# Four-layer graph network stack with gated update, neighbour search and residuals

A Trainium2 kernel in raw Bass, and a series of changes to it. Each change is traced through the code, then its result is given.

The kernel runs four graph layers and a last aggregation over 4096 nodes, held as eight blocks of 512. `Plan` works out at build time a list of visits, each of which multiplies half a block of the adjacency with one or two layers' operands, and lists the per-block steps that PE, ACT and DVE issue after given visits. SP streams adjacency units through a ring of ten SBUF slots; PE accumulates in four rotating PSUM banks, ACT and DVE split values into high and low parts for the three-product matmuls, and ACT moves sums out of PSUM. Each engine runs its own queue, and counting semaphores such as `used`, `moved`, `mix_full` and `firstlo_ready` order writers and readers. Closest neighbours are then found, weighted and added before the final rows are stored.

## The inputs

The reference program's inputs, by name, type and shape:

~~~text
x: float32 [4096, 128]
adj: float32 [4096, 4096]
L0_gnn_W: float32 [128, 256]
L0_gnn_b: float32 [128]
L1_gnn_W: float32 [128, 128]
L1_gnn_b: float32 [128]
L2_gnn_W_msg: float32 [128, 128]
L2_gnn_b_msg: float32 [128]
L2_gnn_W_ih: float32 [384, 128]
L2_gnn_W_hh: float32 [384, 128]
L2_gnn_b_ih: float32 [384]
L2_gnn_b_hh: float32 [384]
L3_gnn_W1: float32 [128, 128]
L3_gnn_b1: float32 [128]
L3_gnn_W2: float32 [128, 128]
L3_gnn_b2: float32 [128]
~~~

## The kernel

This version passes the check below. Parts that the changes do not touch are left out, as marked.

~~~python
import concourse.bass as bass
from concourse import mybir
from collections import namedtuple
from contextlib import ExitStack
P = 128
N = 4096
BLK = 512
TPB = BLK // P
NB = N // BLK
NT = N // P
UK = 2
HALVES = TPB // UK
UNITS = NB * HALVES
SLOTS = 10
STAGED = 6
BANKS = 4
TOPK = 4
GSLOTS = 8
(IDENT, W_SELF, W_NEIGH, W_L1, W_MSG, W_IR, W_IZ, W_IN, W_HR, W_HZ, W_HN, W_LAP1, W_LAP2,
 ROW_L1, ROW_LAP1, ROW_LAP2) = range(16)
(C_L0, C_MSG, C_IR, C_IZ, C_IN, C_HR, C_HZ, C_HN) = range(8)
PACK = 16 * P + 8
Visit = namedtuple("Visit", "n b u feeds split")
Pending = namedtuple("Pending", "us engine p b name")
SPLIT_US, WHOLE_US = 1.38, 1.73
LEAD = {"PE": 0, "ACT": 4, "DVE": 3}
CHAIN = {
    0: (("ACT", "move_out", 0.3), ("PE", "mix", 2.0), ("ACT", "mix_out", 3.5), ("DVE", "degrees", 5.5),
        ("ACT", "degree_roots", 5.5), ("PE", "natural", 6.5), ("DVE", "residual", 9.5), ("ACT", "roots", 10.5),
        ("DVE", "normalise", 10.5), ("PE", "h_transposes", 13.5), ("ACT", "rectify", 14.0), ("PE", "operand", 15.0),
        ("ACT", "operand_out", 15.5), ("DVE", "operand_rest", 20.0)),
    1: (("DVE", "add_out", 0.3), ("ACT", "move_out", 0.3), ("PE", "natural", 1.8), ("DVE", "l1_rows", 3.5),
        ("ACT", "squares", 6.0), ("DVE", "square_floor", 7.5), ("ACT", "norms", 8.0), ("DVE", "residual", 9.5),
        ("ACT", "roots", 12.5), ("DVE", "normalise", 12.5), ("PE", "h_transposes", 15.3), ("ACT", "rectify", 17.3),
        ("PE", "operand", 18.0), ("ACT", "operand_out", 19.3), ("DVE", "operand_rest", 19.8)),
    2: (("DVE", "add_out", 0.3), ("ACT", "move_out", 4.5), ("PE", "gates_rz", 5.8), ("ACT", "sigmoids", 9.5),
        ("PE", "gates_n", 10.0), ("DVE", "reset", 12.5), ("ACT", "candidate", 15.5), ("DVE", "update", 15.5),
        ("PE", "natural", 21.2), ("DVE", "residual", 23.8), ("ACT", "roots", 26.0), ("DVE", "normalise", 26.0),
        ("PE", "h_transposes", 28.8), ("ACT", "rectify", 28.8), ("PE", "operand", 31.0),
        ("ACT", "operand_out", 33.5), ("DVE", "operand_rest", 35.0)),
    3: (("DVE", "add_out", 0.3), ("ACT", "move_out", 0.3), ("PE", "natural", 1.8), ("DVE", "lap_rows", 3.0),
        ("PE", "z_transposes", 5.5), ("ACT", "z_out", 6.5), ("ACT", "squares", 7.0), ("DVE", "z_rest", 7.2),
        ("DVE", "square_parts", 9.0), ("PE", "square_row", 11.0), ("ACT", "aug_out", 12.0)),
}
STAGGER = {0: 11.0, 1: 16.0, 2: 14.0, 3: 9.0}
OWN_US = {0: 4.0, 1: 1.9, 2: 7.9, 3: 1.8}
FILL = 6
WHOLE_BESIDE_SCANS = tuple(range(UNITS))
WHOLE_LAST = (7, 15)
LAST_US, NEAR_US, NEAR_FIRST = 1.5, 6.1, 9.0
class Plan:
    def __init__(self):
        self.visits, self.due = [], {"PE": {}, "ACT": {}, "DVE": {}}
        self.rank, self.spans, self.at_hand = {}, {}, {}
        self.us, self.begun, self.pending = 0.0, 0.0, []
        left = {(p, b): set(range(NB)) for p in range(4) for b in range(NB)}
        for p in range(4):
            order = list(range(NB)) if p % 2 == 0 else list(range(NB))[::-1]
            newest, early, filled = order[0], 0, 0
            while p and filled < FILL:
                b = order[early]
                early, filled = early + 1, filled + len(left[p, b] - {newest})
                for kb in sorted(left[p, b] - {newest}):
                    self.visit(p, b, kb, left, False)
            for b in order[:early]:
                if newest in left[p, b]:
                    self.visit(p, b, newest, left, False)
                self.finish(p, b)
            for b in order[early:]:
                while left[p, b]:
                    self.visit(p, b, self.next_of(p, b, left), left, p < 3)
                if (p + 1, b, p) in self.spans:
                    self.pending.append(Pending(self.us + (3.8, 0.3, 12.0)[p], "ACT", p + 1, b, "part_out"))
                self.finish(p, b)
        self.rows_end = len(self.visits)
        self.place(0.0, flush=True)
        for n in range(UNITS * NB):
            b, j = n // UNITS, n % UNITS
            u = j if b else (NB - 1 - j // HALVES) * HALVES + j % HALVES
            self.visits.append(Visit(len(self.visits), b, u, (4,), j not in (WHOLE_BESIDE_SCANS, WHOLE_LAST)[b > 0]))
            self.spans.setdefault((4, b, 4), [len(self.visits) - 1, 0])[1] = len(self.visits) - 1
        opened = sorted(self.spans, key=lambda g: (self.spans[g][0], g[0]))
        self.bank = {g: i % BANKS for i, g in enumerate(opened)}
        self.bank_before = {g: opened[i - BANKS] for i, g in enumerate(opened) if i >= BANKS}
        self.near_due = {}
        for t in range(NT):
            at = min(UNITS + int((NEAR_FIRST + NEAR_US * t) / LAST_US), UNITS * NB)
            self.near_due.setdefault(self.rows_end + at, []).append(t)
        self.split_count, n = {}, 0
        for v in self.visits:
            self.split_count[v.n], n = n, n + v.split
        self.moved, self.added = {}, {}
        for at in sorted(self.due["ACT"]):
            for name, p, b in self.due["ACT"][at]:
                if name in ("move_out", "part_out"):
                    self.moved[name, p, b] = len(self.moved) + 1
        for at in sorted(self.due["DVE"]):
            for name, p, b in self.due["DVE"][at]:
                if name == "add_out":
                    self.added[p, b] = len(self.added) + 1
        for b in range(NB):
            self.moved["move_out", 4, b] = len(self.moved) + 1
    def next_of(self, p, b, left):
        now = len(self.visits)
        fresh = [kb for kb in left[p, b] if p == 3 or (p, kb) not in self.rank]
        ready = [kb for kb in left[p, b] if self.at_hand.get((p + 1, kb), now + 1) <= now]
        return min(fresh) if fresh else min(ready, key=lambda kb: self.rank[p, kb]) if ready else \
            min(left[p, b], key=lambda kb: self.rank[p, kb])
    def visit(self, p, b, kb, left, may_share):
        if p and (p, kb) not in self.at_hand:
            self.place(0.0, flush=True)
        share = may_share and kb in left[p + 1, b] and self.at_hand.get((p + 1, kb), 1 << 20) <= len(self.visits)
        feeds = (p, p + 1) if share else (p,)
        for half in range(HALVES):
            n = len(self.visits)
            self.visits.append(Visit(n, b, kb * HALVES + half, feeds, p > 0 or share))
            for q in feeds:
                self.spans.setdefault((q, b, p), [n, n])[1] = n
            self.us += len(feeds) * SPLIT_US if p > 0 or share else WHOLE_US
            self.place(self.us)
        for q in feeds:
            left[q, b].discard(kb)
    def place(self, until, flush=False):
        now, kept = len(self.visits) - 1, []
        for s in sorted(self.pending):
            if s.us <= until or flush:
                at = now if flush else now + LEAD[s.engine]
                at = max(at, max(self.due[s.engine], default=0))
                self.due[s.engine].setdefault(at, []).append((s.name, s.p, s.b))
                if s.name == "operand_rest":
                    self.at_hand[s.p + 1, s.b] = at + 1
            else:
                kept.append(s)
        self.pending = kept
    def finish(self, p, b):
        self.rank[p, b] = sum(1 for q, _ in self.rank if q == p)
        begin = max(self.us, self.begun + STAGGER[p]) if self.rank[p, b] else self.us
        self.begun = begin
        for engine, name, after in CHAIN[p]:
            if name in ("add_out", "move_out"):
                if p in (0, 2) and name == "move_out" or (name == "add_out") == ((p, b, p - 1) in self.spans):
                    self.pending.append(Pending(self.us + after, engine, p, b, name))
            else:
                self.pending.append(Pending(begin + after, engine, p, b, name))
        self.us += OWN_US[p]
PLAN = Plan()
class Steps:
    def __init__(self, eng, sem):
        self.eng, self.sem, self.n = eng, sem, 0
    def add(self, ins):
        ins.then_inc(self.sem, 1)
        self.n += 1
    def settle(self):
        self.eng.wait_ge(self.sem, self.n)
def gnn_stack(nc, x_in, at_in, pack_in, scaled_rows, out):
    fp32, bf16, u32, r32 = mybir.dt.float32, mybir.dt.bfloat16, mybir.dt.uint32, mybir.dt.float32r
    ALU, ACT = mybir.AluOpType, mybir.ActivationFunctionType
    ctx = ExitStack()
    with ctx:
        def sb(name, shape, dt=fp32):
            return ctx.enter_context(nc.sbuf_tensor(name, shape, dt))
        def sem(name):
            return ctx.enter_context(nc.semaphore(name))
        place = [(nc.sbuf_base + 31) // 32 * 32]
        def at(name, shape, dt, offset):
            return nc.alloc_sbuf_tensor_at(name, shape, dt, offset=offset)
        def take(name, kib):
            place[0] += kib * 1024
            ctx.enter_context(nc.sbuf_tensor(name, [P, kib * 256], fp32))
            return place[0] - kib * 1024
# ... lines 171 to 186 left out
        X = sb("X", [P, NB, TPB, P])
# ... lines 188 to 226 left out
        ps = ctx.enter_context(nc.psum_tensor("ps", [P, 8, BLK], fp32))
        TB, GB, AUX = 4, 5, 6
# ... lines 229 to 240 left out
        first_scaled, first_ready, firsthi_ready, firstlo_ready = (
            sem("first_scaled"), sem("first_ready"), sem("firsthi_ready"), sem("firstlo_ready"))
        mix_full, mixed = sem("mix_full"), sem("mixed")
        nat_full = sem("nat_full")
        stats_ready, std_ready, hn_ready = sem("stats_ready"), sem("std_ready"), sem("hn_ready")
# ... lines 246 to 279 left out
        def _(sp):
            def load_x(b):
                sp.dma_start(X[:, b, :, :], x_in[:, b, :, :]).then_inc(x_loaded[b], 16)
            def load_unit(v):
                s = v.n % SLOTS
                if v.n >= SLOTS:
                    sp.wait_ge(used, v.n - SLOTS + 1)
                    if v.n - SLOTS < NB * UNITS:
                        sp.wait_ge(summed, v.n - SLOTS + 1)
                sp.dma_start(ring[:, s, :, :], at_in[v.b, v.u, :, :, :]).then_inc(at_loaded[s], 16)
            def send(b):
                sp.wait_ge(x_final, b + 1)
                sp.dma_start(out[b, :, :, :], X[:, b, :, :]).then_inc(out_stored, 16)
            sent = 0
            load_x(0)
            load_unit(PLAN.visits[0])
            sp.dma_start(pack[:, 0:3 * P], pack_in[:, 0:3 * P]).then_inc(pack_loaded, 16)
            load_x(1)
            for v in PLAN.visits[1:NB - 2]:
                load_unit(v)
                load_x(v.n + 1)
            load_x(NB - 1)
            sp.dma_start(pack[:, 3 * P:PACK], pack_in[:, 3 * P:PACK]).then_inc(rest_loaded, 16)
            for v in PLAN.visits[NB - 2:SLOTS]:
                load_unit(v)
            for v in PLAN.visits[SLOTS:]:
                load_unit(v)
                for t in PLAN.near_due.get(v.n - SLOTS - 2, ()):
                    if t % TPB == TPB - 1:
                        send(t // TPB)
                        sent += 1
            for b in range(sent, NB):
                send(b)
            sp.wait_ge(out_stored, 16 * NB)
        @block.tensor
        def _(pe):
            mm = nc.tensor.matmul
            def begin(q, b, p):
                g = (q, b, p)
                if g in PLAN.bank_before:
                    r, c, at_p = PLAN.bank_before[g]
                    if r > at_p:
                        pe.wait_ge(moved, PLAN.moved["part_out", r, c])
                    elif (r, c) in PLAN.added:
                        pe.wait_ge(added, PLAN.added[r, c])
                    else:
                        pe.wait_ge(moved, PLAN.moved["move_out", r, c])
            def operand_of(v, q, p):
                kb = v.u // HALVES
                if q == 0 and v.split:
                    pe.wait_ge(firstlo_ready, kb + 1)
                elif q == 0:
                    pe.wait_ge(first_ready, kb + 1)
                elif q < 4:
                    pe.wait_ge(g_ready, nth_h(q - 1, kb) - NB)
                elif v.b == 0:
                    pe.wait_ge(lastlo_ready if v.split else last_ready, NB - kb)
                else:
                    pe.wait_ge(lastlo_ready, NB)
            def visit(v):
                p, s, kb = v.feeds[0], v.n % SLOTS, v.u // HALVES
                for q in v.feeds:
                    if PLAN.spans[q, v.b, p][0] == v.n:
                        begin(q, v.b, p)
                    if v.u % HALVES == 0:
                        operand_of(v, q, p)
                if v.split:
                    pe.wait_ge(lower_ready, PLAN.split_count[v.n] + 1)
                else:
                    pe.wait_ge(at_loaded[s], loaded_value(v.n))
                for q in v.feeds:
                    acc, odd = ps[:, PLAN.bank[q, v.b, p], :], 1 if q == 4 else q % 2
                    first, last = PLAN.spans[q, v.b, p]
                    for k in range(UK):
                        t = v.u % HALVES * UK + k
                        start, stop = v.n == first and k == 0, v.n == last and k == UK - 1
                        if v.split:
                            hi, lo = A_hi[:, slot_of(v), k, :], A_lo[:, s, k, :]
                            mm(acc, G_hi[odd][:, kb, t, :], hi, start=start, stop=False)
                            mm(acc, G_hi[odd][:, kb, t, :], lo, start=False, stop=False)
                            done = mm(acc, G_lo[odd][:, kb, t, :], hi, start=False, stop=stop)
                        else:
                            G = G_first if q == 0 else G_last
                            done = mm(acc, G[:, kb, t, :], ring[:, s, k, :], start=start, stop=stop)
                done.then_inc(used, 1)
            def natural(p, b):
                if p == 2:
                    pe.wait_ge(u_ready, nth_in(p, b))
                    if rank[p, b]:
                        pe.wait_ge(raw_ready, rank[p, b])
                    src = cand
                elif p in (0, 4):
                    if p == 0:
                        pe.wait_ge(mixed, nth_in(0, b))
                    else:
                        pe.wait_ge(moved, PLAN.moved["move_out", p, b])
                    src = rows_T[:, (b if p == 4 else rank[p, b]) % 2, :]
                else:
                    if (p, b) in PLAN.added:
                        pe.wait_ge(added, PLAN.added[p, b])
                    else:
                        pe.wait_ge(moved, PLAN.moved["move_out", p, b])
                    src = sums_of(p, b)
                bank = TB
                if p == 4:
                    bank = TB + b % BANKS
                    if b >= BANKS:
                        pe.wait_ge(x_final, b - BANKS + 1)
                elif p == 3 and rank[p, b]:
                    pe.wait_ge(zlo_ready, rank[p, b])
                elif p == 3:
                    pe.wait_ge(raw_ready, NB)
                else:
                    pe.wait_ge(hTs_ready, nth_h(p, b) - 1)
                for n in range(TPB):
                    last = nc.tensor.transpose(ps[:, bank, n * P:(n + 1) * P], src[:, n * P:(n + 1) * P], ident)
                last.then_inc(nat_full, 1)
            def mix(b):
                degree_sums(b)
                pe.wait_ge(moved, PLAN.moved["move_out", 0, b])
                if rank[0, b]:
                    pe.wait_ge(mixed, rank[0, b])
                mm(ps[:, AUX + 1, :], w(W_NEIGH), rows_T[:, rank[0, b] % 2, :], start=True, stop=False)
                pe.wait_ge(hTs_ready, b + 1)
                mm(ps[:, AUX + 1, :], w(W_SELF), in_a[:, b, :], start=False, stop=True).then_inc(mix_full, 1)
            def h_transposes(p, b):
                pe.wait_ge(hn_ready, nth_hn(p, b))
                for n in range(TPB):
                    last = nc.tensor.transpose(ps[:, TB, n * P:(n + 1) * P], hn[:, n, :], ident)
                last.then_inc(hT_full, 1)
            def first_transposes(b):
                pe.wait_ge(first_ready, b + 1)
                if b >= 2:
                    pe.wait_ge(hTs_ready, b - 1)
                for n in range(TPB):
                    last = nc.tensor.transpose(ps[:, first_hT[b % 2], n * P:(n + 1) * P], G_first[:, b, n, :], ident)
                last.then_inc(hT_full, 1)
            def operand(p, b):
                h = nth_h(p, b)
                pe.wait_ge(hTs_ready, h)
# ... lines 420 to 425 left out
                if p == 2:
# ... lines 427 to 429 left out
                    last.then_inc(raw_full, 1)
            def degree_sums(b):
                pe.wait_ge(colsum_ready, nth_in(0, b))
                if rank[0, b]:
                    pe.wait_ge(pair_ready, rank[0, b])
                for n in range(TPB):
                    last = mm(ps[:, AUX, n:n + 1], folded[:, n * P:(n + 1) * P], ones[:, :],
                              start=True, stop=True)
                last.then_inc(degree_full, 1)
            def gates_rz(b):
                pe.wait_ge(moved, PLAN.moved["move_out", 2, b])
                if rank[2, b]:
                    pe.wait_ge(t_ready, rank[2, b])
# ... lines 443 to 448 left out
            def gates_n(b):
                pe.wait_ge(rz_ready, nth_in(2, b))
                mm(ps[:, AUX, :], w(W_IN), sums_of(2, b), start=True, stop=True)
                mm(ps[:, AUX + 1, :], w(W_HN), in_a[:, b, :], start=True, stop=True).then_inc(n_full, 1)
            def z_transposes(b):
                pe.wait_ge(z_ready, nth_in(3, b))
                for n in range(TPB):
                    last = nc.tensor.transpose(ps[:, TB, n * P:(n + 1) * P], nat[:, n, :], ident)
                last.then_inc(zT_full, 1)
# ... lines 458 to 484 left out
            for v in PLAN.visits[:UNITS]:
# ... lines 486 to 490 left out
                if v.n == UNITS - 1:
                    pe.wait_ge(rest_loaded, 16)
                for name, p, b in PLAN.due["PE"].get(v.n, ()):
                    step(name, p, b)
# ... lines 495 to 512 left out
            def pair_rows(i):
                for half in range(2):
                    pe.wait_ge(half_out, 2 * i + half - 1)
                    pair_columns(seek[i], columns[4 * half:4 * half + 4])
            def first_pairs(cs):
                for c in cs:
                    pe.wait_ge(aug_ready, nth_in(3, c))
                    pe.wait_ge(zlo_ready, nth_in(3, c))
                pair_columns(seek[0], cs)
            last_row = seek_blocks[-1]
            natural(3, last_row)
            pe.wait_ge(added, len(PLAN.added))
            first_pairs(columns[0:4])
# ... lines 526 to 531 left out
            for v in PLAN.visits[PLAN.rows_end:]:
                visit(v)
                if v.b and v.u == 2 + (v.b == 1):
                    natural(4, v.b - 1)
            natural(4, NB - 1)
        @block.scalar
        def _(act):
            def f(out_ap, in_ap, func, **k):
                return nc.scalar.activation(out_ap, in_ap, func, **k)
            def move_out(p, b):
                if p == 2 and (p, b) in PLAN.added:
                    act.wait_ge(added, PLAN.added[p, b])
                    f(sums_of(p, b), sums_of(p, b), ACT.Relu, bias=col(C_MSG)).then_inc(moved, 1)
# ... lines 545 to 551 left out
                if p in (0, 4):
                    ins = f(rows_T[:, c % 2, :], acc, ACT.Copy)
                elif p == 2:
                    ins = f(sums_of(p, b), acc, ACT.Relu, bias=col(C_MSG))
                else:
                    if p == 3:
                        act.wait_ge(n_full, nth_in(2, b))
                    ins = f(sums_of(p, b), acc, ACT.Copy)
                ins.then_inc(moved, 1)
            def mix_out(b):
                act.wait_ge(mix_full, nth_in(0, b))
                f(rows_T[:, rank[0, b] % 2, :], ps[:, AUX + 1, :], ACT.Relu, bias=col(C_L0)).then_inc(mixed, 1)
            def part_out(p, b):
                act.wait_ge(used, PLAN.spans[p, b, p - 1][1] + 1)
                if p == 1:
                    act.wait_ge(mix_full, nth_in(0, b))
                if p == 3:
                    act.wait_ge(n_full, nth_in(2, b))
                f(sums_of(p, b), ps[:, PLAN.bank[p, b, p - 1], :], ACT.Copy).then_inc(moved, 1)
            def roots(h, odd=0):
                act.wait_ge(stats_ready, h + 1)
                f(std[:, odd, :], meanvar[:, odd, :, 1], ACT.Sqrt, bias=eps_ln[:, :]).then_inc(std_ready, 1)
            def rectify(p, b):
                act.wait_ge(hT_full, nth_h(p, b))
                if p == 1:
                    f(in_a[:, b, :], ps[:, TB, :], ACT.Relu)
                if nth_hn(p, b) > 1:
                    act.wait_ge(g_full, nth_hn(p, b) - 1)
                if p == 2 and rank[p, b]:
                    act.wait_ge(raw_full, rank[p, b])
                f(hTs[:, :], ps[:, TB, :], ACT.Relu).then_inc(hTs_ready, 1)
            def operand_out(p, b):
                act.wait_ge(g_full, nth_hn(p, b))
                if p == 1:
                    last = f(flat(G_hi[0], b), ps[:, GB, :], ACT.Copy)
                else:
                    act.wait_ge(inv_ready, nth_in(0, b))
                    for n in range(TPB):
                        last = f(G_hi[1][:, b, n, :], ps[:, GB, n * P:(n + 1) * P], ACT.Copy,
                                 scale=inv_root[:, b, 1 if p == 0 else 0, n:n + 1])
                last.then_inc(ghi_ready, 1)
                if p == 2:
                    act.wait_ge(raw_full, nth_in(2, b))
                    f(flat(G_last, b), ps[:, TB, :], ACT.Copy).then_inc(raw_ready, 1)
            def degree_roots(b):
                act.wait_ge(pair_ready, nth_in(0, b))
                f(deg_root[:, :, :], deg_pair[:, :, :], ACT.Sqrt).then_inc(root_ready, 1)
# ... lines 599 to 613 left out
            def norms(b):
                act.wait_ge(ssmax_ready, nth_in(1, b))
                f(norm[:, :], ssum[:, :], ACT.Sqrt).then_inc(norm_ready, 1)
            def sigmoids(b):
                act.wait_ge(rz_full, nth_in(2, b))
                if rank[2, b]:
                    act.wait_ge(u_ready, rank[2, b])
                else:
                    act.wait_ge(bias_ready, 1)
                f(gate_r, ps[:, AUX, :], ACT.Sigmoid, bias=gate_bias[:, 0:1])
                f(gate_z, ps[:, AUX + 1, :], ACT.Sigmoid, bias=gate_bias[:, 1:2]).then_inc(rz_ready, 1)
            def candidate(b):
                act.wait_ge(t_ready, nth_in(2, b))
                f(new, cand, ACT.Tanh, bias=col(C_IN)).then_inc(n_ready, 1)
            def z_out(b):
                act.wait_ge(zT_full, nth_in(3, b))
                f(z_hi[:, b, :], ps[:, TB, :], ACT.Copy).then_inc(zhi_ready, 1)
            def aug_out(b):
                act.wait_ge(sqrow_full, nth_in(3, b))
                f(sq_aug[:, b, :], ps[0:3, GB, :], ACT.Copy).then_inc(aug_ready, 1)
            def scale_neighbours(t):
                slot = landing[:, t % GSLOTS, :, :]
                act.wait_ge(gathered[t % GSLOTS], 16 * TOPK * (t // GSLOTS + 1))
                for r in range(TOPK):
                    last = f(slot[:, r, :], slot[:, r, :], ACT.Copy, scale=simil[:, t, r:r + 1])
                last.then_inc(scaled_ready, 1)
            def upper(v):
                s = v.n % SLOTS
                act.wait_ge(at_loaded[s], loaded_value(v.n))
                if v in STAGED_BEFORE:
                    act.wait_ge(used, STAGED_BEFORE[v].n + 1)
                f(A_hi[:, slot_of(v), :, :], ring[:, s, :, :], ACT.Copy).then_inc(upper_ready, 1)
            def step(name, p, b):
                if name == "move_out":
                    move_out(p, b)
                elif name == "part_out":
                    part_out(p, b)
                elif name == "mix_out":
                    mix_out(b)
                elif name == "roots":
                    roots(nth_h(p, b) - 1)
                elif name == "rectify":
                    rectify(p, b)
                elif name == "operand_out":
                    operand_out(p, b)
                elif name == "degree_roots":
                    degree_roots(b)
                elif name == "squares":
                    squares(p, b)
# ... lines 663 to 669 left out
                    z_out(b)
                else:
                    aug_out(b)
            def first_rows(b):
                act.wait_ge(first_scaled, b + 1)
                for n in range(TPB):
                    last = f(G_first[:, b, n, :], X[:, b, n, :], ACT.Relu, scale=first_scale[:, b % 2, n:n + 1],
                             bias=first_bias[:, b % 2, n:n + 1])
                last.then_inc(first_ready, 1)
            def first_turned(b):
                act.wait_ge(hT_full, b + 1)
                f(in_a[:, b, :], ps[:, first_hT[b % 2], :], ACT.Copy).then_inc(hTs_ready, 1)
            def first_upper(b):
                f(flat(G_hi[0], b), flat(G_first, b), ACT.Copy).then_inc(firsthi_ready, 1)
            act.wait_ge(consts_set, 1)
            f(warm[:, :], ones[:, :], ACT.Sqrt)
            roots(0)
            for b in range(NB):
                first_rows(b)
                if b + 1 < NB:
                    roots(b + 1, (b + 1) % 2)
                if b:
                    first_turned(b - 1)
            first_turned(NB - 1)
            act.wait_ge(rest_loaded, 16)
            last_row = seek_blocks[-1]
            for v in PLAN.visits[:PLAN.rows_end]:
                if UNITS <= v.n < UNITS + NB:
                    first_upper(v.n - UNITS)
                if v.split:
                    upper(v)
                for name, p, b in PLAN.due["ACT"].get(v.n, ()):
                    step(name, p, b)
            for n in sorted(n for n in PLAN.due["ACT"] if n >= PLAN.rows_end):
                for name, p, b in PLAN.due["ACT"][n]:
                    step(name, p, b)
            def pair_out(i):
                t = seek[i]
                if i >= 2:
                    act.wait_ge(scanned, i - 1)
                for half in range(2):
# ... lines 711 to 715 left out
            def similarity(m):
                rows = simil[:, TPB * seek_blocks[m]:TPB * (seek_blocks[m] + 1), :]
                act.wait_ge(clamp_ready, m + 1)
                f(rows, rows, ACT.Sqrt, scale=-1.0, bias=eps_d2[:, :]).then_inc(dist_ready, 1)
                act.wait_ge(dist_ready, m + 1)
                f(rows, rows, ACT.Exp, scale=-0.5).then_inc(simil_ready, 1)
            def new_roots(m):
                rows = slice(TPB * seek_blocks[m], TPB * (seek_blocks[m] + 1))
                act.wait_ge(deg2_ready, m + 1)
                f(root2[:, rows], deg2[:, rows], ACT.Sqrt).then_inc(root2_ready, 1)
            def scale_last(m):
                b = seek_blocks[m]
                act.wait_ge(d2_ready, m + 1)
                for n in range(TPB):
                    last = f(G_last[:, b, n, :], G_last[:, b, n, :], ACT.Copy,
                             scale=d2inv[:, TPB * b + n:TPB * b + n + 1])
                last.then_inc(last_ready, 1)
                act.wait_ge(last_ready, m + 1)
                f(flat(G_hi[1], b), flat(G_last, b), ACT.Copy).then_inc(lasthi_ready, 1)
            act.wait_ge(negsq_ready, 1)
            for m in range(NB - 1):
                for k in range(TPB):
                    if k == 0:
                        act.wait_ge(negsq_ready, m + 1)
                    pair_out(TPB * m + k)
                    if k == 0 and m:
                        similarity(m - 1)
                    elif k == 1 and m:
                        new_roots(m - 1)
                    elif k == 2 and m:
                        scale_last(m - 1)
            m = NB - 1
# ... lines 748 to 769 left out
        def _(dve):
            v_ = nc.vector
            own = Steps(dve, dve_step)
            def statistics(h, b, odd=0):
                for n in range(TPB):
                    last = v_.bn_stats(stats[:, odd, n, :], X[:, b, n, :])
                own.add(last)
                own.settle()
                for n in range(TPB):
                    last = v_.bn_aggr(meanvar[:, odd, n, :], stats[:, odd, n, :])
                last.then_inc(stats_ready, 1)
            def normalise(h, b):
                dve.wait_ge(std_ready, h + 1)
                own.add(v_.reciprocal(rstd[:, :], std[:, 0, :]))
# ... lines 784 to 789 left out
                last.then_inc(hn_ready, 1)
            def operand_rest(p, b):
                odd = (p + 1) % 2
                dve.wait_ge(ghi_ready, nth_in(p, b) + NB * p)
# ... lines 794 to 803 left out
            def add_unit(v):
                s, j = v.n % SLOTS, v.n % UNITS
                dve.wait_ge(at_loaded[s], loaded_value(v.n))
                half = colsum[:, j % 2 * UK:j % 2 * UK + UK, :]
                if j < 2:
                    if v.b and j == 0:
                        dve.wait_ge(colsum_ready, v.b)
                    ins = v_.tensor_copy(half, ring[:, s, :, :])
                else:
                    dve.wait_ge(summed, v.n - 1)
                    ins = v_.tensor_tensor(half, half, ring[:, s, :, :], ALU.add)
                ins.then_inc(summed, 1)
            def fold(b):
                dve.wait_ge(summed, UNITS * (b + 1))
                own.add(v_.tensor_tensor(colsum[:, 0:2, :], colsum[:, 0:2, :], colsum[:, 2:4, :], ALU.add))
                own.settle()
                if b:
                    dve.wait_ge(degree_full, b)
                v_.tensor_tensor(folded, colsum[:, 0, :], colsum[:, 1, :], ALU.add).then_inc(colsum_ready, 1)
            def degrees(b):
                dve.wait_ge(degree_full, nth_in(0, b))
                if rank[0, b]:
                    dve.wait_ge(root_ready, rank[0, b])
                v_.tensor_copy(degree[:, b, :], ps[:, AUX, 0:TPB])
                v_.tensor_copy(deg_pair[:, 0, :], ps[:, AUX, 0:TPB])
                v_.tensor_scalar(deg_pair[:, 1, :], ps[:, AUX, 0:TPB], 1.0, None, ALU.add).then_inc(pair_ready, 1)
            def add_out(p, b):
                dve.wait_ge(used, row_end(p, b))
                dve.wait_ge(moved, PLAN.moved["part_out", p, b])
                v_.tensor_tensor(sums_of(p, b), sums_of(p, b), ps[:, PLAN.bank[p, b, p], :],
                                 ALU.add).then_inc(added, 1)
            def residual(p, b):
                if p == 0:
                    dve.wait_ge(root_ready, nth_in(0, b))
# ... lines 838 to 861 left out
            def square_floor(b):
                dve.wait_ge(ss_ready, nth_in(1, b))
                v_.tensor_scalar(ssum[:, :], ssum[:, :], 1e-24, None, ALU.max).then_inc(ssmax_ready, 1)
            def reset(b):
                dve.wait_ge(n_full, nth_in(2, b))
                own.add(v_.scalar_tensor_tensor(cand, ps[:, AUX + 1, :], col(C_HN), gate_r, ALU.add, ALU.mult))
                own.settle()
                v_.tensor_tensor(cand, cand, ps[:, AUX, :], ALU.add).then_inc(t_ready, 1)
            def update(b):
                dve.wait_ge(n_ready, nth_in(2, b))
                own.add(v_.tensor_tensor(cand, in_a[:, b, :], new, ALU.subtract))
                own.settle()
                own.add(v_.tensor_tensor(cand, cand, gate_z, ALU.mult))
                own.settle()
                v_.tensor_tensor(cand, cand, new, ALU.add).then_inc(u_ready, 1)
# ... lines 877 to 887 left out
            def z_rest(b):
                dve.wait_ge(zhi_ready, nth_in(3, b))
                v_.tensor_tensor(z_lo[:, b, :], ps[:, TB, :], z_hi[:, b, :].bitcast(fp32),
                                 ALU.subtract).then_inc(zlo_ready, 1)
# ... lines 892 to 907 left out
            def lower(v):
                s, count = v.n % SLOTS, PLAN.split_count[v.n]
                dve.wait_ge(upper_ready, count + 1)
                v_.tensor_tensor(A_lo[:, s, :, :], ring[:, s, :, :], A_hi[:, slot_of(v), :, :].bitcast(fp32),
                                 ALU.subtract).then_inc(lower_ready, 1)
            def step(name, p, b):
                if name == "add_out":
                    add_out(p, b)
                elif name == "degrees":
                    degrees(b)
                elif name == "residual":
                    residual(p, b)
                elif name == "normalise":
                    normalise(nth_h(p, b) - 1, b)
                elif name == "operand_rest":
                    operand_rest(p, b)
                elif name == "l1_rows":
                    l1_rows(b)
# ... lines 926 to 935 left out
                else:
                    square_parts(b)
            def first_statistics(b):
                dve.wait_ge(x_loaded[b], 16)
                statistics(b, b, b % 2)
            def first_rows(b):
                dve.wait_ge(std_ready, b + 1)
                if b >= 2:
                    dve.wait_ge(first_ready, b - 1)
                scale = first_scale[:, b % 2, :]
                own.add(v_.reciprocal(scale, std[:, b % 2, :]))
                own.settle()
                v_.scalar_tensor_tensor(first_bias[:, b % 2, :], meanvar[:, b % 2, :, 0], -1.0, scale,
                                        ALU.mult, ALU.mult).then_inc(first_scaled, 1)
            first_statistics(0)
            first_rows(0)
            first_statistics(1)
            for v in PLAN.visits[:UNITS]:
                add_unit(v)
                if v.u % 2 == 0 and v.u // 2 + 1 < NB:
                    first_rows(v.u // 2 + 1)
                    if v.u // 2 + 2 < NB:
                        first_statistics(v.u // 2 + 2)
            fold(0)
            def first_lower(b):
                dve.wait_ge(firsthi_ready, b + 1)
                v_.tensor_tensor(flat(G_lo[0], b), flat(G_first, b), flat(G_hi[0], b).bitcast(fp32),
                                 ALU.subtract).then_inc(firstlo_ready, 1)
            dve.wait_ge(rest_loaded, 16)
            v_.tensor_copy(ident16[:, :], ident)
            v_.tensor_tensor(gate_bias[:, :], pack[:, 16 * P + C_IR:16 * P + C_IR + 2],
                             pack[:, 16 * P + C_HR:16 * P + C_HR + 2], ALU.add).then_inc(bias_ready, 1)
            for v in PLAN.visits[:UNITS]:
                for name, p, b in PLAN.due["DVE"].get(v.n, ()):
                    step(name, p, b)
            for v in PLAN.visits[UNITS:PLAN.rows_end]:
                if v.feeds[0] == 0:
                    add_unit(v)
                if v.n < UNITS + NB:
                    first_lower(v.n - UNITS)
                if v.split:
                    lower(v)
                if v.feeds[0] == 0 and v.n % UNITS == UNITS - 1:
                    fold(v.b)
                for name, p, b in PLAN.due["DVE"].get(v.n, ()):
                    step(name, p, b)
            for n in sorted(n for n in PLAN.due["DVE"] if n >= PLAN.rows_end):
                for name, p, b in PLAN.due["DVE"][n]:
                    step(name, p, b)
            def scan(i):
                t = seek[i]
                dve.wait_ge(half_out, 2 * i + 2)
                row = scores[i % 2][:, :]
                own.add(v_.max(best[:, t, :], row))
                own.settle()
                v_.max_index(best_at[:, t, :], best[:, t, :], row).then_inc(scanned, 1)
            def clamp(m):
                b = seek_blocks[m]
                own.settle()
                v_.tensor_scalar(simil[:, TPB * b:TPB * (b + 1), :], best[:, TPB * b:TPB * (b + 1), 0:TOPK],
                                 0.0, None, ALU.min).then_inc(clamp_ready, 1)
            def new_degrees(m):
                b = seek_blocks[m]
                rows = slice(TPB * b, TPB * (b + 1))
                dve.wait_ge(simil_ready, m + 1)
                own.add(v_.reduce_sum(deg2[:, rows], simil[:, rows, :], axis=mybir.AxisListType.X))
                own.settle()
                v_.tensor_tensor(deg2[:, rows], deg2[:, rows], degree[:, b, :], ALU.add).then_inc(deg2_ready, 1)
            def new_inverse(m):
                rows = slice(TPB * seek_blocks[m], TPB * (seek_blocks[m] + 1))
                dve.wait_ge(root2_ready, m + 1)
                v_.reciprocal(d2inv[:, rows], root2[:, rows]).then_inc(d2_ready, 1)
            def last_rest(m):
                b = seek_blocks[m]
                dve.wait_ge(lasthi_ready, m + 1)
                v_.tensor_tensor(flat(G_lo[1], b), flat(G_last, b), flat(G_hi[1], b).bitcast(fp32),
                                 ALU.subtract).then_inc(lastlo_ready, 1)
            def weigh(t):
                k = t % TPB
                dve.wait_ge(scaled_ready, t + 1)
                slot = landing[:, t % GSLOTS, :, :]
                own.add(v_.tensor_tensor(slot[:, 0:2, :], slot[:, 0:2, :], slot[:, 2:4, :], ALU.add))
                own.settle()
                v_.tensor_tensor(near[:, k, :], slot[:, 0, :], slot[:, 1, :], ALU.add).then_inc(weighted, 1)
            def last_rows(b):
# ... lines 1021 to 1029 left out
                own.settle()
                v_.tensor_tensor(flat(X, b), flat(X, b), wide(nat), ALU.add).then_inc(x_final, 1)
            for i in range(NT - 2):
                scan(i)
# ... lines 1034 to 1082 left out
_STAGED = [v for v in PLAN.visits if v.split]
STAGED_BEFORE = {v: _STAGED[i - STAGED] for i, v in enumerate(_STAGED) if i >= STAGED}
def kernel(**inputs):
# ... lines 1086 to 1103 left out
    aps = [nc.dram_tensor(n, a.shape, fp32, kind="ExternalInput").ap() for n, a in arrays.items()]
    scaled_rows = nc.dram_tensor("scaled_rows", (N, P), fp32, kind="Internal").ap()
    out = nc.dram_tensor("out_rows", (NB, P, TPB, P), fp32, kind="ExternalOutput").ap()
# ... lines 1107 to 1111 left out
~~~

## The check

Each version is built for the chip and then run in the instruction-level simulator with its race detector on. The run must end, and the outputs must be finite and agree with the reference within bounds. A version can fail by a data race (a PSUM bank conflict among them), a semaphore race, a deadlock, NaN or inf, wrong values, a read of memory that it has not written, or a refusal by the build. The simulator fills memory that was never written with NaN and refuses most reads of bytes that still belong to an earlier tile.

## Change 1, to the kernel above

~~~diff
--- before.py
+++ after.py
@@ -25,10 +25,10 @@
 SPLIT_US, WHOLE_US = 1.38, 1.73
 LEAD = {"PE": 0, "ACT": 4, "DVE": 3}
 CHAIN = {
-    0: (("ACT", "move_out", 0.3), ("PE", "mix", 2.0), ("ACT", "mix_out", 3.5), ("DVE", "degrees", 5.5),
-        ("ACT", "degree_roots", 5.5), ("PE", "natural", 6.5), ("DVE", "residual", 9.5), ("ACT", "roots", 10.5),
-        ("DVE", "normalise", 10.5), ("PE", "h_transposes", 13.5), ("ACT", "rectify", 14.0), ("PE", "operand", 15.0),
-        ("ACT", "operand_out", 15.5), ("DVE", "operand_rest", 20.0)),
+    0: (("ACT", "move_out", 0.3), ("PE", "mix", 1.5), ("ACT", "mix_out", 3.0), ("PE", "natural", 4.5),
+        ("DVE", "degrees", 6.0), ("ACT", "degree_roots", 6.0), ("DVE", "residual", 7.5), ("ACT", "roots", 8.5),
+        ("DVE", "normalise", 8.5), ("PE", "h_transposes", 11.5), ("ACT", "rectify", 12.0), ("PE", "operand", 13.0),
+        ("ACT", "operand_out", 13.5), ("DVE", "operand_rest", 20.0)),
     1: (("DVE", "add_out", 0.3), ("ACT", "move_out", 0.3), ("PE", "natural", 1.8), ("DVE", "l1_rows", 3.5),
         ("ACT", "squares", 6.0), ("DVE", "square_floor", 7.5), ("ACT", "norms", 8.0), ("DVE", "residual", 9.5),
         ("ACT", "roots", 12.5), ("DVE", "normalise", 12.5), ("PE", "h_transposes", 15.3), ("ACT", "rectify", 17.3),
@@ -70,7 +70,7 @@
                 while left[p, b]:
                     self.visit(p, b, self.next_of(p, b, left), left, p < 3)
                 if (p + 1, b, p) in self.spans:
-                    self.pending.append(Pending(self.us + (3.8, 0.3, 12.0)[p], "ACT", p + 1, b, "part_out"))
+                    self.pending.append(Pending(self.us + (12.0 if p == 2 else 0.3), "ACT", p + 1, b, "part_out"))
                 self.finish(p, b)
         self.rows_end = len(self.visits)
         self.place(0.0, flush=True)
@@ -298,10 +298,11 @@
             for v in PLAN.visits[1:NB - 2]:
                 load_unit(v)
                 load_x(v.n + 1)
+            load_x(NB - 2)
             load_x(NB - 1)
-            sp.dma_start(pack[:, 3 * P:PACK], pack_in[:, 3 * P:PACK]).then_inc(rest_loaded, 16)
             for v in PLAN.visits[NB - 2:SLOTS]:
                 load_unit(v)
+            sp.dma_start(pack[:, 3 * P:PACK], pack_in[:, 3 * P:PACK]).then_inc(rest_loaded, 16)
             for v in PLAN.visits[SLOTS:]:
                 load_unit(v)
                 for t in PLAN.near_due.get(v.n - SLOTS - 2, ()):
@@ -327,7 +328,7 @@
             def operand_of(v, q, p):
                 kb = v.u // HALVES
                 if q == 0 and v.split:
-                    pe.wait_ge(firstlo_ready, kb + 1)
+                    pe.wait_ge(firstlo_ready, NB - 1)
                 elif q == 0:
                     pe.wait_ge(first_ready, kb + 1)
                 elif q < 4:
@@ -363,6 +364,8 @@
                             done = mm(acc, G[:, kb, t, :], ring[:, s, k, :], start=start, stop=stop)
                 done.then_inc(used, 1)
             def natural(p, b):
+                if p == 0:
+                    degree_sums(b)
                 if p == 2:
                     pe.wait_ge(u_ready, nth_in(p, b))
                     if rank[p, b]:
@@ -395,7 +398,6 @@
                     last = nc.tensor.transpose(ps[:, bank, n * P:(n + 1) * P], src[:, n * P:(n + 1) * P], ident)
                 last.then_inc(nat_full, 1)
             def mix(b):
-                degree_sums(b)
                 pe.wait_ge(moved, PLAN.moved["move_out", 0, b])
                 if rank[0, b]:
                     pe.wait_ge(mixed, rank[0, b])
@@ -563,8 +565,6 @@
                 f(rows_T[:, rank[0, b] % 2, :], ps[:, AUX + 1, :], ACT.Relu, bias=col(C_L0)).then_inc(mixed, 1)
             def part_out(p, b):
                 act.wait_ge(used, PLAN.spans[p, b, p - 1][1] + 1)
-                if p == 1:
-                    act.wait_ge(mix_full, nth_in(0, b))
                 if p == 3:
                     act.wait_ge(n_full, nth_in(2, b))
                 f(sums_of(p, b), ps[:, PLAN.bank[p, b, p - 1], :], ACT.Copy).then_inc(moved, 1)
@@ -679,23 +679,22 @@
             def first_turned(b):
                 act.wait_ge(hT_full, b + 1)
                 f(in_a[:, b, :], ps[:, first_hT[b % 2], :], ACT.Copy).then_inc(hTs_ready, 1)
-            def first_upper(b):
-                f(flat(G_hi[0], b), flat(G_first, b), ACT.Copy).then_inc(firsthi_ready, 1)
             act.wait_ge(consts_set, 1)
             f(warm[:, :], ones[:, :], ACT.Sqrt)
             roots(0)
             for b in range(NB):
-                first_rows(b)
                 if b + 1 < NB:
                     roots(b + 1, (b + 1) % 2)
+                first_rows(b)
                 if b:
                     first_turned(b - 1)
             first_turned(NB - 1)
+            for b in range(NB - 1):
+                act.wait_ge(first_ready, b + 1)
+                f(flat(G_hi[0], b), flat(G_first, b), ACT.Copy).then_inc(firsthi_ready, 1)
             act.wait_ge(rest_loaded, 16)
             last_row = seek_blocks[-1]
             for v in PLAN.visits[:PLAN.rows_end]:
-                if UNITS <= v.n < UNITS + NB:
-                    first_upper(v.n - UNITS)
                 if v.split:
                     upper(v)
                 for name, p, b in PLAN.due["ACT"].get(v.n, ()):
@@ -950,14 +949,16 @@
             first_statistics(0)
             first_rows(0)
             first_statistics(1)
+            first_rows(1)
+            first_statistics(2)
             for v in PLAN.visits[:UNITS]:
                 add_unit(v)
-                if v.u % 2 == 0 and v.u // 2 + 1 < NB:
-                    first_rows(v.u // 2 + 1)
-                    if v.u // 2 + 2 < NB:
-                        first_statistics(v.u // 2 + 2)
+                if v.u % 2 == 0 and v.u // 2 + 2 < NB:
+                    first_rows(v.u // 2 + 2)
+                    if v.u // 2 + 3 < NB:
+                        first_statistics(v.u // 2 + 3)
             fold(0)
-            def first_lower(b):
+            for b in range(NB - 1):
                 dve.wait_ge(firsthi_ready, b + 1)
                 v_.tensor_tensor(flat(G_lo[0], b), flat(G_first, b), flat(G_hi[0], b).bitcast(fp32),
                                  ALU.subtract).then_inc(firstlo_ready, 1)
@@ -971,8 +972,6 @@
             for v in PLAN.visits[UNITS:PLAN.rows_end]:
                 if v.feeds[0] == 0:
                     add_unit(v)
-                if v.n < UNITS + NB:
-                    first_lower(v.n - UNITS)
                 if v.split:
                     lower(v)
                 if v.feeds[0] == 0 and v.n % UNITS == UNITS - 1:
~~~

The change retimes layer 0's steps, moves `degree_sums` into `natural`, queues `part_out` earlier without its `mix_full` wait, splits `G_first` in early loops, and reorders loads, adding `load_x(NB - 2)`. Two things are to be checked: whether every write to a block of `X` has landed before `statistics` reads it, and whether `part_out(1, b)` writes `sums_of(1, b)` only once `mix(b)` no longer needs those bytes.

`PLAN.visits[1:NB - 2]` holds visits 1 to 5, and each calls `load_x(v.n + 1)`, so that loop already loads blocks 2 to 6. `NB - 2` is 6. The added `load_x(NB - 2)` is a second `dma_start` into `X[:, 6, :, :]`, with no wait between the two, and both add 16 to `x_loaded[6]`. By the Trainium skill's page "DMA: Bandwidth & Descriptors", a later write on one queue may finish before an earlier one. The two writes are unordered, which is a data race. Both carry the same bytes, yet a chip can be harmed: `first_statistics(6)` waits for 16 of 32 increments, and 16 can come from both transfers while one engine's share is still missing.

`part_out(1, b)`, due at 0.3, stands ahead of `mix_out` at 3.0 and has no `mix_full` wait, so it may overwrite `in_a[:, b, :]` before `mix(b)` reads it: `sums_of` is defined in lines left out, but the removed wait shows that `sums_of(1, b)` shares bytes with an operand of `mix(b)`, and `in_a[:, b, :]` is the one held per block. This second fault comes later: it needs a finished shared row, while both loads precede SP's first wait.

Verdict: it fails with a data race.

Result: the version failed with a data race.

~~~text
RaceCondition: Single-core race (core 0)
WRITE(X) without proper synchronization with prior op WRITE(X) that updates x_loaded6 to 16, but this WRITE only waited on x_loaded6 >= 0. Both are SDMA packets (numbered per (queue, engine) ring, over the whole run, in the order their producers registered them): prior is packets on HWDGE queue of SP (qSPDynamicHW) engines 0,1,2,3,4,5,6,7,8,9,10,11,12,13,14,15 (#13 on engine 0); current is packets on HWDGE queue of SP (qSPDynamicHW) engines 0,1,2,3,4,5,6,7,8,9,10,11,12,13,14,15 (#14 on engine 0): same ring (engine 0), but no packet from #13 up to (not including) #14 carries DMB or WB, and a bi [cut]
[cut]
~~~

## Change 2, to the kernel above

~~~diff
--- before.py
+++ after.py
@@ -25,10 +25,10 @@
 SPLIT_US, WHOLE_US = 1.38, 1.73
 LEAD = {"PE": 0, "ACT": 4, "DVE": 3}
 CHAIN = {
-    0: (("ACT", "move_out", 0.3), ("PE", "mix", 2.0), ("ACT", "mix_out", 3.5), ("DVE", "degrees", 5.5),
-        ("ACT", "degree_roots", 5.5), ("PE", "natural", 6.5), ("DVE", "residual", 9.5), ("ACT", "roots", 10.5),
-        ("DVE", "normalise", 10.5), ("PE", "h_transposes", 13.5), ("ACT", "rectify", 14.0), ("PE", "operand", 15.0),
-        ("ACT", "operand_out", 15.5), ("DVE", "operand_rest", 20.0)),
+    0: (("ACT", "move_out", 0.3), ("PE", "mix", 1.5), ("ACT", "mix_out", 3.0), ("PE", "natural", 4.5),
+        ("DVE", "degrees", 6.0), ("ACT", "degree_roots", 6.0), ("DVE", "residual", 7.5), ("ACT", "roots", 8.5),
+        ("DVE", "normalise", 8.5), ("PE", "h_transposes", 11.5), ("ACT", "rectify", 12.0), ("PE", "operand", 13.0),
+        ("ACT", "operand_out", 13.5), ("DVE", "operand_rest", 20.0)),
     1: (("DVE", "add_out", 0.3), ("ACT", "move_out", 0.3), ("PE", "natural", 1.8), ("DVE", "l1_rows", 3.5),
         ("ACT", "squares", 6.0), ("DVE", "square_floor", 7.5), ("ACT", "norms", 8.0), ("DVE", "residual", 9.5),
         ("ACT", "roots", 12.5), ("DVE", "normalise", 12.5), ("PE", "h_transposes", 15.3), ("ACT", "rectify", 17.3),
@@ -70,7 +70,7 @@
                 while left[p, b]:
                     self.visit(p, b, self.next_of(p, b, left), left, p < 3)
                 if (p + 1, b, p) in self.spans:
-                    self.pending.append(Pending(self.us + (3.8, 0.3, 12.0)[p], "ACT", p + 1, b, "part_out"))
+                    self.pending.append(Pending(self.us + (3.3, 0.3, 12.0)[p], "ACT", p + 1, b, "part_out"))
                 self.finish(p, b)
         self.rows_end = len(self.visits)
         self.place(0.0, flush=True)
@@ -299,9 +299,9 @@
                 load_unit(v)
                 load_x(v.n + 1)
             load_x(NB - 1)
-            sp.dma_start(pack[:, 3 * P:PACK], pack_in[:, 3 * P:PACK]).then_inc(rest_loaded, 16)
             for v in PLAN.visits[NB - 2:SLOTS]:
                 load_unit(v)
+            sp.dma_start(pack[:, 3 * P:PACK], pack_in[:, 3 * P:PACK]).then_inc(rest_loaded, 16)
             for v in PLAN.visits[SLOTS:]:
                 load_unit(v)
                 for t in PLAN.near_due.get(v.n - SLOTS - 2, ()):
@@ -327,7 +327,7 @@
             def operand_of(v, q, p):
                 kb = v.u // HALVES
                 if q == 0 and v.split:
-                    pe.wait_ge(firstlo_ready, kb + 1)
+                    pe.wait_ge(firstlo_ready, NB - 1)
                 elif q == 0:
                     pe.wait_ge(first_ready, kb + 1)
                 elif q < 4:
@@ -363,6 +363,8 @@
                             done = mm(acc, G[:, kb, t, :], ring[:, s, k, :], start=start, stop=stop)
                 done.then_inc(used, 1)
             def natural(p, b):
+                if p == 0:
+                    degree_sums(b)
                 if p == 2:
                     pe.wait_ge(u_ready, nth_in(p, b))
                     if rank[p, b]:
@@ -395,7 +397,6 @@
                     last = nc.tensor.transpose(ps[:, bank, n * P:(n + 1) * P], src[:, n * P:(n + 1) * P], ident)
                 last.then_inc(nat_full, 1)
             def mix(b):
-                degree_sums(b)
                 pe.wait_ge(moved, PLAN.moved["move_out", 0, b])
                 if rank[0, b]:
                     pe.wait_ge(mixed, rank[0, b])
@@ -563,8 +564,6 @@
                 f(rows_T[:, rank[0, b] % 2, :], ps[:, AUX + 1, :], ACT.Relu, bias=col(C_L0)).then_inc(mixed, 1)
             def part_out(p, b):
                 act.wait_ge(used, PLAN.spans[p, b, p - 1][1] + 1)
-                if p == 1:
-                    act.wait_ge(mix_full, nth_in(0, b))
                 if p == 3:
                     act.wait_ge(n_full, nth_in(2, b))
                 f(sums_of(p, b), ps[:, PLAN.bank[p, b, p - 1], :], ACT.Copy).then_inc(moved, 1)
@@ -679,23 +678,22 @@
             def first_turned(b):
                 act.wait_ge(hT_full, b + 1)
                 f(in_a[:, b, :], ps[:, first_hT[b % 2], :], ACT.Copy).then_inc(hTs_ready, 1)
-            def first_upper(b):
-                f(flat(G_hi[0], b), flat(G_first, b), ACT.Copy).then_inc(firsthi_ready, 1)
             act.wait_ge(consts_set, 1)
             f(warm[:, :], ones[:, :], ACT.Sqrt)
             roots(0)
             for b in range(NB):
-                first_rows(b)
                 if b + 1 < NB:
                     roots(b + 1, (b + 1) % 2)
+                first_rows(b)
                 if b:
                     first_turned(b - 1)
             first_turned(NB - 1)
+            for b in range(NB - 1):
+                act.wait_ge(first_ready, b + 1)
+                f(flat(G_hi[0], b), flat(G_first, b), ACT.Copy).then_inc(firsthi_ready, 1)
             act.wait_ge(rest_loaded, 16)
             last_row = seek_blocks[-1]
             for v in PLAN.visits[:PLAN.rows_end]:
-                if UNITS <= v.n < UNITS + NB:
-                    first_upper(v.n - UNITS)
                 if v.split:
                     upper(v)
                 for name, p, b in PLAN.due["ACT"].get(v.n, ()):
@@ -950,14 +948,16 @@
             first_statistics(0)
             first_rows(0)
             first_statistics(1)
+            first_rows(1)
+            first_statistics(2)
             for v in PLAN.visits[:UNITS]:
                 add_unit(v)
-                if v.u % 2 == 0 and v.u // 2 + 1 < NB:
-                    first_rows(v.u // 2 + 1)
-                    if v.u // 2 + 2 < NB:
-                        first_statistics(v.u // 2 + 2)
+                if v.u % 2 == 0 and v.u // 2 + 2 < NB:
+                    first_rows(v.u // 2 + 2)
+                    if v.u // 2 + 3 < NB:
+                        first_statistics(v.u // 2 + 3)
             fold(0)
-            def first_lower(b):
+            for b in range(NB - 1):
                 dve.wait_ge(firsthi_ready, b + 1)
                 v_.tensor_tensor(flat(G_lo[0], b), flat(G_first, b), flat(G_hi[0], b).bitcast(fp32),
                                  ALU.subtract).then_inc(firstlo_ready, 1)
@@ -971,8 +971,6 @@
             for v in PLAN.visits[UNITS:PLAN.rows_end]:
                 if v.feeds[0] == 0:
                     add_unit(v)
-                if v.n < UNITS + NB:
-                    first_lower(v.n - UNITS)
                 if v.split:
                     lower(v)
                 if v.feeds[0] == 0 and v.n % UNITS == UNITS - 1:
~~~

The change retimes layer 0's steps, moves `degree_sums` into `natural`, drops `part_out`'s `mix_full` wait, and splits `NB - 1` blocks of `G_first` in early loops. Two things are to be checked: whether ACT's queue always places `part_out(1, b)` behind a step that has waited for `mix(b)`, and whether no split visit with `q == 0` reads the last block of `G_hi[0]` or `G_lo[0]`.

A layer-0 row makes 16 visits of at least 1.73, and `OWN_US[0]` adds 4.0, so rows finish at least 31.68 apart, more than the 11.0 of `STAGGER[0]`. Hence `begin` equals `self.us`: `mix_out` is due at +3.0 and `part_out` at +3.3. `place` walks `sorted(self.pending)` and never lowers `at`, so ACT issues `mix_out(b)` first. That step waits on `mix_full` for `nth_in(0, b)`, the value the dropped line awaited, and the `W_SELF` matmul that reads `in_a[:, b, :]` raises it. ACT's queue is strict FIFO (the Trainium skill, "PSUM — Partial Sum Buffer"), so `part_out(1, b)` writes after that read.

A split visit with `q == 0` needs `at_hand` for `(1, kb)`, which is set when `operand_rest` of row `kb` is placed, after `finish(0, kb)`. `finish(0, 7)` follows the last layer-0 visit, so `kb` is at most 6. Both `for b in range(NB - 1)` loops cover blocks 0 to 6, and PE's wait for 7 equals DVE's seven increments of `firstlo_ready`.

Verdict: it passes the check.

Result: the version passed the check.

## Change 3, on top of change 2

~~~diff
--- before.py
+++ after.py
@@ -70,7 +70,7 @@
                 while left[p, b]:
                     self.visit(p, b, self.next_of(p, b, left), left, p < 3)
                 if (p + 1, b, p) in self.spans:
-                    self.pending.append(Pending(self.us + (3.3, 0.3, 12.0)[p], "ACT", p + 1, b, "part_out"))
+                    self.pending.append(Pending(self.us + (12.0 if p == 2 else 0.3), "ACT", p + 1, b, "part_out"))
                 self.finish(p, b)
         self.rows_end = len(self.visits)
         self.place(0.0, flush=True)
@@ -327,7 +327,7 @@
             def operand_of(v, q, p):
                 kb = v.u // HALVES
                 if q == 0 and v.split:
-                    pe.wait_ge(firstlo_ready, NB - 1)
+                    pe.wait_ge(firstlo_ready, kb + 1)
                 elif q == 0:
                     pe.wait_ge(first_ready, kb + 1)
                 elif q < 4:
@@ -564,6 +564,8 @@
                 f(rows_T[:, rank[0, b] % 2, :], ps[:, AUX + 1, :], ACT.Relu, bias=col(C_L0)).then_inc(mixed, 1)
             def part_out(p, b):
                 act.wait_ge(used, PLAN.spans[p, b, p - 1][1] + 1)
+                if p == 1:
+                    act.wait_ge(mix_full, nth_in(0, b))
                 if p == 3:
                     act.wait_ge(n_full, nth_in(2, b))
                 f(sums_of(p, b), ps[:, PLAN.bank[p, b, p - 1], :], ACT.Copy).then_inc(moved, 1)
~~~

The change queues layer 0's `part_out` at 0.3 instead of 3.3, restores its `mix_full` wait, and makes split first-layer visits wait for `kb + 1` on `firstlo_ready`. Two things are to be checked: whether `mix(b)` can finish while ACT stands at `part_out(1, b)`, and whether `kb + 1` never exceeds the `NB - 1` increments that `firstlo_ready` receives.

`move_out(0, b)` and `part_out(1, b)` are both due at `self.us + 0.3`, and the tuples then sort by `p`, so ACT issues the move first. `mix(b)` waits for `moved` at that move's count, for `mixed` at `rank[0, b]`, raised by `mix_out` of earlier rows, and for `hTs_ready` at `b + 1`. The last is at most 8, and eight `first_turned` calls supply it before ACT's row loop. None of the three stands at or behind `part_out(1, b)`, so PE finishes `mix(b)` and `mix_full` releases ACT. The increment sits on the `W_SELF` matmul, which reads `in_a[:, b, :]`, so the copy into `sums_of(1, b)` follows that read.

A visit with `q == 0` is split only when it is shared, which requires `at_hand` for `(1, kb)` and therefore a finished row `kb`. Row 7 finishes after the last layer-0 visit, so `kb + 1` is at most 7. DVE raises `firstlo_ready` seven times, in the order of blocks 0 to 6, each after `firsthi_ready` for that block. The count `kb + 1` covers both halves of block `kb`.

Verdict: it passes the check.

Result: the version passed the check.
